# A change to a kernel

A Trainium2 kernel in raw Bass. Each change is traced through the code before it is run; then its result is given, and at the end why.

## The inputs

From the reference program:

~~~python
kernel_name = 'mk_xattn_ffn_d1_seqx_r8_d5d75f'
~~~

The reference program's inputs, by name, type and shape:

~~~text
x: float32 [8, 56, 128]
ctx_1024: float32 [8, 1500, 128]
L0_xattn_Wq: float32 [128, 1024]
L0_xattn_Wk: float32 [128, 1024]
L0_xattn_Wv: float32 [128, 1024]
L0_xattn_Wo: float32 [1024, 128]
L0_ffn_phi_w: float32 [2048, 128]
L0_ffn_phi_b: float32 [2048]
L0_ffn_expert_w: float32 [64, 128, 128]
L0_ffn_expert_b: float32 [64, 128]
~~~

## The kernel

This version passes the check below. Parts that the changes do not touch are left out, as marked.

~~~python
from contextlib import ExitStack
import concourse.bass as bass
from concourse import mybir
F32 = mybir.dt.float32
F32R = mybir.dt.float32r
ALU = mybir.AluOpType
ACT = mybir.ActivationFunctionType
AX = mybir.AxisListType
def xattn_softmoe_kernel(
    nc: bass.Bass,
    x: bass.AP,
    ctx_1024: bass.AP,
# ... lines 13 to 21 left out
):
    B, T, D = x.shape
    M = ctx_1024.shape[1]
    INNER = Wq.shape[1]
    DH = 64
    HEADS = INNER // DH
    ROWS = HEADS * T
    NT = ROWS // 128
    NC = 12
    CK = M // NC
    KB = 3
    KW = M // KB
    CPB = NC // KB
    PAIRS = B // 2
    PT = 2 * T
    TOK = B * T
    EPS = 1e-5
    SCALE = DH ** -0.5
    N_EXP, _, H = expert_w.shape
# ... lines 41 to 44 left out
    NQ = TOK // PT
    LC = SLOTS // 512
    BW = 256
# ... lines 48 to 51 left out
    NP = 5
    PLACES = ((0, 1, 2, 3, 4, 0, 1), (3, 4, 0, 1, 2, 3, 4))
# ... lines 54 to 57 left out
    with ExitStack() as ctx:
        def sem(name):
            return ctx.enter_context(nc.semaphore(name))
# ... lines 61 to 63 left out
        turned = ctx.enter_context(nc.psum_tensor("turned", [128, 2, 512], F32))
        acc = ctx.enter_context(nc.psum_tensor("acc", [128, 512], F32))
        misc = ctx.enter_context(nc.psum_tensor("misc", [128, 2, 512], F32))
        ident = sb("ident", [128, 128])
        zero = sb("zero", [128, 1])
        neghalf = sb("neghalf", [128, NQ])
        x_sb = sb("x_sb", [PT, NQ, D])
        b_hl = sb("b_hl", [128, BW], F32R)
        pick = sb("pick", [128, BR], F32R)
        x2n = sb("x2n", [PT, NQ, D])
        lnbuf = sb("lnbuf", [PT, NQ, 6])
        lnmv = sb("lnmv", [PT, NQ, 2])
        lnvar = sb("lnvar", [PT, NQ])
        lnrs = sb("lnrs", [PT, NQ])
        place = [(nc.sbuf_base + 63) // 64 * 64]
        def at(name, shape, dt, address):
            return nc.alloc_sbuf_tensor_at(name, shape, dt, offset=address)
# ... lines 81 to 85 left out
        def take(name, shape, dt=F32):
            address = place[0]
            place[0] += (nbytes(shape) + 31) // 32 * 32
            return at(name, shape, dt, address), address
        pT_h, pT_h_at = take("pT_h", [128, NP, NC, 128], F32R)
        pT_l, pT_l_at = take("pT_l", [128, NP, NC, 128], F32R)
        TILE = nbytes([1, NC, 128])
        prob0, prob_at = take("prob0", [128, M])
        prob = [prob0, take("prob1", [128, M])[0]]
        ctx_nh0, n0_at = take("ctx_nh0", [CK, NC, D], F32R)
        ctx_nl0, _ = take("ctx_nl0", [CK, NC, D], F32R)
        ctx_nh1, n1_at = take("ctx_nh1", [CK, NC, D], F32R)
        ctx_nl1, _ = take("ctx_nl1", [CK, NC, D], F32R)
# ... lines 99 to 105 left out
        wqk, wqk_at = take("wqk", [D, HEADS, D])
# ... lines 107 to 109 left out
        ctx_raw, raw_at = take("ctx_raw", [CK, NC, D])
# ... lines 111 to 116 left out
        xnT, xnT_at = take("xnT", [D, TOK])
        x2nT = yT = xnT
        small, _ = take("small", [128, 36])
        bankmax = small[:, 0:2 * KB].rearrange("p (u k) -> p u k", u=2)
# ... lines 121 to 126 left out
        _, stat0_at = take("stat0", [PT, 96])
        _, stat1_at = take("stat1", [PT, 96])
        assert place[0] <= nc.sbuf_usable_end
        KB4 = 4096
        wq_sb = at("wq_sb", [D, INNER], F32, pT_h_at)
# ... lines 132 to 138 stand in the diff
        AHEAD = (6, 7, 2, 3, 4, 5)
        QKB = nbytes([1, HEADS, T])
        NA = T * len(AHEAD)
        ahead = at("ahead", [D, len(AHEAD), HEADS, T], F32, qk_raw_at - 3 * QKB)
        assert qk_raw_at - 3 * QKB >= wqk_at
        wqk_h = at("wqk_h", [D, HEADS, D], F32R, phi_at)
        wqk_l = at("wqk_l", [D, HEADS, D], F32R, disp0_at)
        xa_h = at("xa_h", [D, NA], F32R, phiT_at)
        xa_l = at("xa_l", [D, NA], F32R, phiT_at + 4 * NA)
        SPLIT_Q = NQ // 2
        phi_h = [at(f"phi_h{c}", [D, 512], F32R, raw_at + 2048 * c if c < 3 else qk_raw_at) for c in range(LC)]
        phi_l = at("phi_l", [D, SLOTS], F32R, phiT_at)
        x2h = at("x2h", [D, SPLIT_Q, PT], F32R, xnT_at + 4 * PT * SPLIT_Q)
        x2l = at("x2l", [D, SPLIT_Q, PT], F32R, xnT_at)
        KB8 = 8192
        phi_sb = at("phi_sb", [128, NS, D], F32, phi_at)
        b_raw = at("b_raw", [128, BW], F32, logit1_at + 2 * QKB)
        logit = [logit0, logit1, at("logit2", [PT, SLOTS], F32, t0_at), at("logit3", [PT, SLOTS], F32, t1_at + KB8)]
        disp = [disp0, at("disp1", [PT, SLOTS], F32, wqk_at), at("disp2", [PT, SLOTS], F32, n0_at),
                at("disp3", [PT, SLOTS], F32, t1_at)]
        comb = logit
        stats_at = [stat0_at, stat1_at, t0_at + KB8, t0_at + KB8 + 384]
        dmax = [at(f"dmax{q}", [PT, N_EXP], F32, stats_at[q]) for q in range(NQ)]
        dsum = dmax
        cmax = [at(f"cmax{q}", [PT, P_SLOT], F32, stats_at[q] + 256) for q in range(NQ)]
        csum = cmax
        combT = at("combT", [128, NS, TOK], F32, pT_h_at)
        ew = at("ew", [D, N_EXP, H], F32, pT_l_at)
        eb = at("eb", [128, NS, H], F32, prob_at + 2048)
        xt = at("xt", [128, NS, D], F32, disp0_at)
        xtT = at("xtT", [128, NS, 128], F32, wqk_at)
        yt = at("yt", [128, NS, H], F32, t0_at)
        out_sb = at("out_sb", [PT, NQ, D], F32, oT_at + 2048)
        xt_st = at("xt_st", [128, NS, 6], F32, rbc_at)
        xt_mv = at("xt_mv", [128, NS, 2], F32, rbc_at + 384)
        xt_var = at("xt_var", [128, NS], F32, rbc_at + 512)
# ... lines 175 to 182 stand in the diff
        ln_stat = sem("ln_stat")
        ln_mv = sem("ln_mv")
        ln_var = sem("ln_var")
        ln_rs = sem("ln_rs")
        xn_ready = sem("xn_ready")
        xnT_pe = sem("xnT_pe")
        xnT_dve = sem("xnT_dve")
# ... lines 190 to 196 stand in the diff
        ctxT_pe = sem("ctxT_pe")
        ctxT_hi = sem("ctxT_hi")
        ctxT_lo = sem("ctxT_lo")
        qk_pe = sem("qk_pe")
        qk_hi = sem("qk_hi")
        qk_lo = sem("qk_lo")
        qk_cp = sem("qk_cp")
        wqk_hi = sem("wqk_hi")
        wqk_lo = sem("wqk_lo")
# ... lines 206 to 286 left out
        ctx_v = ctx_1024.rearrange("b (p j) d -> b p j d", j=NC)
        x_v = x.rearrange("(q b) t d -> (b t) q d", b=2)
        out_v = out.rearrange("(q b) t d -> (b t) q d", b=2)
        S0, S1, S2, T0, T1, ACC, M0, M1 = range(8)
        def bank(k):
            return [scores[:, 0, :], scores[:, 1, :], scores[:, 2, :], turned[:, 0, :],
                    turned[:, 1, :], acc[:, :], misc[:, 0, :], misc[:, 1, :]][k]
        RING = (T0, T1, S1, S2)
        LOGIT_BANKS = ((M0, M0, M1, M0), (M0, M0, M1, M0), (M0, M1, M0, M1), RING)
        SLOT_BANKS = (S0, ACC, M1, M0)
        def blocks4(ap, w=128):
            return ap[:, 0:4 * w].rearrange("p (h c) -> p h c", h=4)
        def rounds_of_qk(t):
            return min(4, -(-(-(-128 * (t + 1) // T)) // 4))
        LAST = PAIRS - 1
        HALF = SLOTS // 2
# ... lines 303 to 319 stand in the diff
                sp.wait_ge(ctxT_pe, KB * b)
                sp.wait_ge(ctx_nat, b)
                sp.dma_start(ctx_raw[:, :, :], ctx_v[b]).then_inc(ctx_in, 16)
            def spread_rden(n, a, grp):
                t0, t1 = GROUPS[grp]
                w = t1 - t0
                row = rden_row[grp].rearrange("r t -> (r t)")[0:128 * w]
                sp.wait_ge(rden_dve, n)
                sp.dma_start(row.rearrange("(r t) -> r t", t=w), rden[:, a * NT + t0:a * NT + t1]).then_inc(rden_out, 16)
                sp.wait_ge(rden_out, 16 * n)
                wait(sp, oT_dve, n - 1)
                sp.dma_start(rbc[:, 0:128 * w], row.partition_broadcast(128)).then_inc(rbc_in, 16)
            load_ctx(1)
            sp.wait_ge(bias_zero, 1)
            for p in (0, 32):
                sp.dma_start(b_raw[p:p + BR, :], phi_b.rearrange("(c e) -> c e", c=BR)).then_inc(bias_in, 16)
            for b in range(B):
# ... lines 337 to 342 left out
                if b == 1:
                    sp.wait_ge(ahead_pe, HEADS)
                    sp.dma_start(phi_sb[:, :, :], phi_w.rearrange("(k p) d -> p k d", p=128)).then_inc(phi_in, 16)
            sp.wait_ge(turned_pe, KB * B * NT)
            eb_v = expert_b.rearrange("(k n) h -> n k h", n=EPT)
            for n in range(EPT):
                sp.dma_start(eb[n * P_SLOT:(n + 1) * P_SLOT, :, :],
                             eb_v[n].partition_broadcast(P_SLOT)).then_inc(eb_in, 16)
            sp.wait_ge(pv_pe, NG * B)
            sp.dma_start(ew[:, :, :], expert_w.rearrange("n d h -> d n h")).then_inc(ew_in, 16)
            for part, (q0, q1) in enumerate(PARTS):
                sp.wait_ge(out_dve, part + 1)
                sp.dma_start(out_v[:, q0:q1, :], out_sb[:, q0:q1, :]).then_inc(stored, 16)
            sp.wait_ge(stored, 16 * len(PARTS))
        @block.gpsimd
        def _(pool):
            gp = nc.gpsimd
            gp.memset(ident[:, :], 0.0).then_inc(zeroed, 1)
            gp.memset(zero[:, :], 0.0).then_inc(zeroed, 1)
            gp.memset(neghalf[:, :], -0.5).then_inc(zeroed, 1)
            pool.wait_ge(zeroed, 3)
            gp.affine_select(out=ident[:, :], in_=ident[:, :], compare_op=ALU.not_equal,
                             fill=1.0, base=0, pattern=[[-1, 128]],
                             channel_multiplier=1).then_inc(ident_ready, 1)
            pool.wait_ge(ident_ready, 1)
# ... lines 368 to 376 stand in the diff
                gp.tensor_tensor(ctx_nh[a][:, :, :].rearrange("p j d -> p (j d)"),
                                 ctx_raw[:, :, :].rearrange("p j d -> p (j d)"),
                                 zero[0:CK, :].broadcast_to([CK, NC * D]), ALU.add).then_inc(nat_hi, 1)
                pool.wait_ge(nat_hi, b + 1)
                gp.tensor_tensor(ctx_nl[a][:, :, :], ctx_raw[:, :, :],
                                 ctx_nh[a][:, :, :].bitcast(F32), ALU.subtract).then_inc(ctx_nat, 1)
            def split_qk(b):
                a = b % 2
                if b == 1:
                    pool.wait_ge(qk_lo, 4)
                    pool.wait_ge(qk_cp, 4)
                    raw = qk_raw[:, :, :]
                else:
                    pool.wait_ge(ahead_act, HEADS)
                    pool.wait_ge(scores_pe, KB * NT * (b - 1))
                    raw = ahead[:, AHEAD.index(b), :, :]
                gp.tensor_tensor(qk_h[a][:, :, :], raw, zero[:, :].unsqueeze(2).broadcast_to([D, HEADS, T]),
                                 ALU.add).then_inc(qkb_hi, 1)
                pool.wait_ge(qkb_hi, b)
# ... lines 396 to 412 stand in the diff
                                 ALU.subtract).then_inc(xa_lo, 1)
            def split_phi():
                pool.wait_ge(x2n_dve, SPLIT_Q + 1)
                pool.wait_ge(logit_pe, LC * SPLIT_Q)
                pool.wait_ge(nat_hi, B)
                pool.wait_ge(ctx_nat, B)
                pool.wait_ge(ctxT_pe, KB * B)
                for c in range(LC):
                    cols = slice(512 * c, 512 * c + 512)
                    gp.tensor_tensor(phi_h[c][:, :], phiT[:, cols], zero[:, :].broadcast_to([D, 512]),
                                     ALU.add).then_inc(phi_hi, 1)
                for c in range(LC):
                    cols = slice(512 * c, 512 * c + 512)
                    pool.wait_ge(phi_hi, c + 1)
                    gp.tensor_tensor(phi_l[:, cols], phiT[:, cols], phi_h[c][:, :].bitcast(F32),
                                     ALU.subtract).then_inc(phi_lo, 1)
            def root(n, q0, q1):
                pool.wait_ge(ln_var, n + 1)
                gp.tensor_tensor(lnrs[:, q0:q1], lnvar[:, q0:q1], neghalf[0:PT, q0:q1],
                                 ALU.pow).then_inc(ln_rs, 1)
            def by_expert(ap):
                return ap[:, :].rearrange("p (n s) -> p n s", n=N_EXP)
            def dispatch_shift(q):
# ... lines 436 to 438 left out
                gp.tensor_tensor(by_expert(disp[q]), by_expert(logit[q]),
                                 dmax[q][:, :].unsqueeze(2).broadcast_to([PT, N_EXP, P_SLOT]),
                                 ALU.subtract).then_inc(dsub_pool, 1)
            def dispatch_scale(q):
                pool.wait_ge(drec_dve, q + 1)
                gp.tensor_tensor(by_expert(disp[q]), by_expert(disp[q]),
                                 dsum[q][:, :].unsqueeze(2).broadcast_to([PT, N_EXP, P_SLOT]),
                                 ALU.mult).then_inc(disp_pool, 1)
            def combine_scale(q):
                pool.wait_ge(crec_dve, q + 1)
                gp.tensor_tensor(by_expert(comb[q]), by_expert(comb[q]),
                                 csum[q][:, :].unsqueeze(1).broadcast_to([PT, N_EXP, P_SLOT]),
                                 ALU.mult).then_inc(comb_pool, 1)
            def combine_shift(q, n0=0, n1=N_EXP):
# ... lines 453 to 455 left out
                gp.tensor_tensor(by_expert(comb[q])[:, n0:n1, :], by_expert(logit[q])[:, n0:n1, :],
                                 cmax[q][:, :].unsqueeze(1).broadcast_to([PT, n1 - n0, P_SLOT]),
                                 ALU.subtract).then_inc(csub_pool, 1)
            def last_scale(c):
                e0, e1 = EPB * c, EPB * c + EPB
                pool.wait_ge(last_drec, c + 1)
                gp.tensor_tensor(by_expert(disp[LAST])[:, e0:e1, :], by_expert(disp[LAST])[:, e0:e1, :],
                                 dsum[LAST][:, e0:e1].unsqueeze(2).broadcast_to([PT, EPB, P_SLOT]),
                                 ALU.mult).then_inc(last_disp, 1)
            def slot_root(r):
                pool.wait_ge(mv_dve, r + 1)
                ks = slice(4 * r, 4 * r + 4)
                gp.tensor_scalar(xt_nb[:, ks], xt_mv[:, ks, 0], -1.0, None, ALU.mult)
                gp.tensor_scalar(xt_var[:, ks], xt_mv[:, ks, 1], EPS, None, ALU.add).then_inc(var_pool, 1)
                pool.wait_ge(var_pool, r + 1)
                gp.tensor_tensor(xt_rs[:, ks], xt_var[:, ks], neghalf[:, 0:4], ALU.pow).then_inc(rs_pool, 1)
                pool.wait_ge(rs_pool, r + 1)
                gp.tensor_tensor(xt_nb[:, ks], xt_nb[:, ks], xt_rs[:, ks], ALU.mult).then_inc(nb_pool, 1)
# ... lines 474 to 483 stand in the diff
            pool.wait_ge(bias_hi, 1)
            gp.tensor_tensor(b_hl[32:64, :], b_raw[32:64, :], b_hl[32:64, :].bitcast(F32),
                             ALU.subtract).then_inc(bias_lo, 1)
            pool.wait_ge(bias_lo, 1)
            split_ctx(2, 0)
# ... lines 489 to 523 left out
            combine_shift(LAST, 0, N_EXP // 2)
            slot_root(2)
            slot_root(3)
        @block.tensor
        def _(pe):
            mm = nc.tensor.matmul
# ... lines 530 to 536 stand in the diff
                    last = tr(misc[:, m, CK * c:CK * c + CK], ctx_raw[:, CPB * k + c, :], ident[0:CK, 0:CK])
                last.then_inc(ctxT_pe, 1)
            def make_qk(r, k):
                for c in range(4):
                    last = mm(bank(k)[:, PT * c:PT * c + PT], wqk[:, 4 * r + c, :],
                              xnT[:, 0:PT], start=True, stop=True)
                last.then_inc(qk_pe, 1)
            def ahead_head(h, m):
                o = misc[:, m, 0:NA]
                mm(o, wqk_h[:, h, :], xa_h[:, :], start=True, stop=False)
                mm(o, wqk_h[:, h, :], xa_l[:, :], start=False, stop=False)
                mm(o, wqk_l[:, h, :], xa_h[:, :], start=False, stop=True).then_inc(ahead_pe, 1)
            def turn_weight(w, half, k):
                for c in range(4):
                    j = 4 * half + c
                    last = tr(bank(k)[:, 128 * c:128 * c + 128], w[:, 128 * j:128 * j + 128], ident[:, :])
                last.then_inc(setup_pe, 1)
            def head_pairs(wT, right, r, k0, k1):
                for c in range(4):
                    j = r // 2 * 4 + c
                    first = mm(bank(k0)[:, 128 * c:128 * c + 128], wT[0:DH, j, :], right[0:DH, j, :],
                               start=True, stop=True)
                    if c == 3:
                        first.then_inc(setup_pe, 1)
                    second = mm(bank(k1)[:, 128 * c:128 * c + 128], wT[DH:128, j, :], right[DH:128, j, :],
                                start=True, stop=True)
# ... lines 563 to 590 stand in the diff
            pe.wait_ge(ctxT_lo, 1)
            turn_ctx(0, 2, 1, first=True)
            def make_scores(g, a, t):
                wait(pe, exp_act, g)
                rows = slice(128 * t, 128 * t + 128)
                hi = qk_h[a][:, :, :].rearrange("p h t -> p (h t)")[:, rows]
                lo = qk_l[a][:, :, :].rearrange("p h t -> p (h t)")[:, rows]
                for k in range(KB):
                    o = scores[:, k, 0:KW]
                    keys = slice(KW * k, KW * k + KW)
                    if g == 0:
                        pe.wait_ge(ctxT_hi, k + 1)
                    mm(o, hi, ctx_th[a][:, keys], start=True, stop=False)
# ... lines 604 to 611 stand in the diff
                wait(pe, pT_lo, KB * g + k - 1)
                if k == 0:
                    pe.wait_ge(exp_act, g + 1)
                for c in range(CPB):
                    j = CPB * k + c
                    last = tr(turned[0:CK, m, 128 * c:128 * c + 128], prob[u][:, CK * j:CK * j + CK],
                              ident[:, :])
                last.then_inc(turned_pe, 1)
            def context_product(b, grp, chunks, by_bank=False):
                a = b % 2
                t0, t1 = GROUPS[grp]
                p0 = PLACES[a][t0]
                p1 = p0 + t1 - t0
                o = acc[:, 0:128 * (t1 - t0)].rearrange("p (t r) -> p t r", r=128)
                if chunks[0] == 0:
                    if not by_bank:
                        pe.wait_ge(pT_lo, KB * (b * NT + t1))
                    pe.wait_ge(ctx_nat, b + 1)
                    wait(pe, oT_dve, NG * b + grp)
                for j in chunks:
                    if by_bank and j % CPB == 0:
                        pe.wait_ge(pT_lo, KB * (b * NT + t1 - 1) + j // CPB + 1)
                    hi, lo = pT_h[0:CK, p0:p1, j, :], pT_l[0:CK, p0:p1, j, :]
                    mm(o, ctx_nh[a][:, j, :], hi, start=(j == 0), stop=False)
                    mm(o, ctx_nh[a][:, j, :], lo, start=False, stop=False)
                    last = mm(o, ctx_nl[a][:, j, :], hi, start=False, stop=(j == NC - 1))
                if chunks[-1] == NC - 1:
                    last.then_inc(pv_pe, 1)
            def spread_last_rden():
                t0, t1 = GROUPS[2]
                for t in range(t0, t1):
                    last = tr(misc[:, 0, 128 * (t - t0):128 * (t - t0) + 128],
                              rden[:, NT + t:NT + t + 1].broadcast_to([128, 128]), ident[:, :])
                last.then_inc(rbc_pe, 1)
            def project(r):
                for h in range(8 * r, 8 * r + 8):
                    last = mm(misc[:, 1, 0:PT].rearrange("p (b t) -> p b t", b=2), wvo[:, h, :],
                              oT[:, :, h, :], start=(h == 0), stop=(h == HEADS - 1))
                return last
            def turn_phi(n, k):
                for c in range(4):
                    last = tr(bank(k)[:, 128 * c:128 * c + 128], phi_sb[:, 4 * n + c, :], ident[:, :])
                last.then_inc(phi_pe, 1)
            def turn_y(q, k):
                pe.wait_ge(y_act, q + 1)
                tr(bank(k)[0:PT, 0:D], yT[:, PT * q:PT * q + PT], ident[:, :]).then_inc(yturn_pe, 1)
            def turn_x2n(q, k):
                pe.wait_ge(x2n_dve, q + 1)
                tr(bank(k)[:, 0:PT], x2n[:, q, :], ident[0:PT, 0:PT]).then_inc(x2nT_pe, 1)
            def logits(q, c):
# ... lines 662 to 670 left out
                for e in range(512 // BW):
                    row = 512 // BW * c + e
                    last = mm(o[:, BW * e:BW * e + BW], pick[:, row:row + 1].broadcast_to([128, PT]),
                              b_hl[:, :], start=False, stop=(e == 512 // BW - 1))
                last.then_inc(logit_pe, 1)
            def mid_step(b, t):
                q = (b - 4) // 2
                if b == 1 and t == 0:
                    pe.wait_ge(wqk_lo, 1)
# ... lines 680 to 685 left out
                if b == 1 and t == 5:
                    pe.wait_ge(ctxT_lo, KB * (b + 2))
# ... lines 688 to 701 left out
            def end_step(b, t):
# ... lines 703 to 708 left out
                if 1 <= t <= 3 and b < B - 1:
                    if t > 1:
                        pe.wait_ge(ctxT_lo, KB * (b + 1) + t - 1)
# ... lines 712 to 734 left out
                if b == 2 and t == 5:
                    pe.wait_ge(ctxT_lo, KB * (b + 2))
                    turn_phi(2, M0)
                if b == 2 and t == 6:
                    pe.wait_ge(phi_cp, 3)
                    turn_phi(3, M0)
                if b in (3, 5) and t == 4:
                    pe.wait_ge(ctxT_lo, KB * (b + 2))
# ... lines 743 to 766 left out
            def share(b, t):
                if t == 0:
                    return (b - 1, 1, range(6, NC)) if b > 0 else None
                if t <= 2:
                    return (b - 1, 2, range(6 * t - 6, 6 * t)) if b > 0 else None
                if t == 6:
                    return (b, 1, range(6)) if b < B - 1 else (b, 1, range(NC))
# ... lines 774 to 776 left out
            def half(b, first=False):
                i, a = b // 2, b % 2
                for t in range(NT):
                    g = b * NT + t
                    before = g > 0
                    u = (g + 1) % 2
# ... lines 783 to 795 stand in the diff
                        turn_probs(g - 1, u, 1)
# ... lines 797 to 817 stand in the diff
                        if t == 3:
# ... lines 819 to 834 stand in the diff
                    if before:
                        turn_probs(g - 1, u, 2)
                    if part:
                        context_product(part[0], part[1], part[2][-1:])
                    if not first:
                        end_step(b, t)
            for b in range(B):
                half(b, first=(b == 0))
            def slots_in(q, r, k0=0, k1=4):
                for k in range(4 * r + k0, 4 * r + k1):
                    last = mm(bank(SLOT_BANKS[r])[:, 128 * (k % 4):128 * (k % 4) + 128],
                              disp[q][:, 128 * k:128 * k + 128], x2n[:, q, :],
                              start=(q == 0 and k % 4 == 0), stop=(q == LAST),
                              skip_group_check=True)
                if q == LAST:
                    last.then_inc(xt_pe, 1)
            def turn_comb(q):
                if q < LAST:
                    pe.wait_ge(comb_pool, q + 1)
                for r in range(4):
# ... lines 855 to 862 left out
                    for c in range(4):
                        k = 4 * r + c
                        last = tr(bank(RING[r])[:, PT * c:PT * c + PT], comb[q][:, 128 * k:128 * k + 128],
                                  ident[0:PT, 0:PT])
                    last.then_inc(combT_pe, 1)
# ... lines 868 to 874 left out
            context_product(B - 1, 2, range(CPB), by_bank=True)
            context_product(B - 1, 2, range(CPB, NC), by_bank=True)
# ... lines 877 to 909 left out
            def turn_xt(r):
                pe.wait_ge(combT_act, 8 + r + 1)
                pe.wait_ge(tanh_act, 4 * r + 4)
                for c in range(4):
                    last = tr(bank(RING[r])[:, 128 * c:128 * c + 128], xt[:, 4 * r + c, :], ident[:, :])
                last.then_inc(xtT_pe, 1)
            def experts(r):
                pe.wait_ge(xtT_act, r + 1)
                for k in range(4 * r, 4 * r + 4):
                    for e in range(EPT):
                        p = slice(P_SLOT * e, P_SLOT * e + P_SLOT)
                        last = mm(bank(SLOT_BANKS[r])[p, 128 * (k % 4):128 * (k % 4) + 128],
                                  xtT[:, k, p], ew[:, EPT * k + e, :], start=True, stop=True)
                last.then_inc(yt_pe, 1)
            def combine(part, r):
                pe.wait_ge(yt_dve, max(r, part) + 1)
                q0, q1 = PARTS[part]
                for k in range(4 * r, 4 * r + 4):
                    for q in range(q0, q1):
                        last = mm(bank(SLOT_BANKS[part])[0:PT, H * (q - q0):H * (q - q0) + H],
                                  combT[:, k, PT * q:PT * q + PT], yt[:, k, :],
                                  start=(k == 0 and q == q0), stop=(k == NS - 1), skip_group_check=True)
                if r == 3:
                    last.then_inc(y2_pe, 1)
# ... lines 934 to 951 left out
        def _(act):
            def copy_out(n, dst, k, scale=None):
                act.wait_ge(setup_pe, n)
                if scale:
                    return nc.scalar.mul(dst, blocks4(bank(k)), scale).then_inc(setup_act, 1)
                return nc.scalar.copy(dst, blocks4(bank(k))).then_inc(setup_act, 1)
            def hi_ctx(b, a, k, m):
                act.wait_ge(ctxT_pe, KB * b + (k + 1))
                nc.scalar.copy(ctx_th[a][:, KW * k:KW * k + KW], misc[:, m, 0:KW]).then_inc(ctxT_hi, 1)
            def hi_qk(r, k):
                act.wait_ge(qk_pe, r + 1)
                both = bank(k)[:, 0:4 * PT].rearrange("p (h b t) -> p b h t", h=4, b=2)
                nc.scalar.copy(qk_h[0][:, 4 * r:4 * r + 4, :], both[:, 0]).then_inc(qk_hi, 1)
            def copy_qk(r, k):
                act.wait_ge(qk_pe, r + 1)
                act.wait_ge(qk_lo, r + 1)
# ... lines 968 to 973 left out
            def hi_probs(g, u, t, k):
                act.wait_ge(turned_pe, KB * g + (k + 1))
# ... lines 976 to 990 left out
            def copy_phi(n, k):
                act.wait_ge(phi_pe, n + 1)
                nc.scalar.copy(phiT[:, 512 * n:512 * n + 512], bank(k)).then_inc(phi_cp, 1)
            def copy_x2nT(q, k):
                act.wait_ge(x2nT_pe, q + 1)
                dst = x2nT[:, PT * q:PT * q + PT] if q < SPLIT_Q else x2h[:, q - SPLIT_Q, :]
                nc.scalar.copy(dst, bank(k)[:, 0:PT]).then_inc(x2nT_act, 1)
            def copy_logits(q, c):
# ... lines 999 to 1001 left out
                nc.scalar.copy(logit[q][:, 512 * c:512 * c + 512],
                               bank(LOGIT_BANKS[q][c])[0:PT, :]).then_inc(logit_act, 1)
            def copy_combT(q):
                for r in range(4):
                    act.wait_ge(combT_pe, 4 * q + r + 1)
                    nc.scalar.copy(combT[:, 4 * r:4 * r + 4, PT * q:PT * q + PT],
                                   blocks4(bank(RING[r]), PT)).then_inc(combT_act, 1)
# ... lines 1009 to 1020 left out
            def mid_step(b, t):
# ... lines 1022 to 1033 left out
                if b in (3, 5, 7) and t == 1:
                    copy_x2nT((b - 3) // 2, M1)
# ... lines 1036 to 1039 left out
            def end_step(b, t):
# ... lines 1041 to 1051 left out
                if b == 2 and 2 <= t <= 3:
                    copy_phi(t - 2, M1)
                if b == 2 and t >= 5:
                    copy_phi(t - 3, M0)
# ... lines 1056 to 1065 left out
            def half(b, first=False):
                i, a = b // 2, b % 2
                for t in range(NT):
# ... lines 1069 to 1072 left out
                        hi_probs(g - 1, 1 - u, (t - 1) % NT, 0)
                    exp_tile(g, u, a, t)
                    mid_step(b, t)
                    if before:
                        hi_probs(g - 1, 1 - u, (t - 1) % NT, 1)
# ... lines 1078 to 1085 stand in the diff
                            copy_qk(2, M1)
                        if t == 2:
                            hi_qk(3, M0)
                            copy_out(11, wvo[:, 0:8:2, :], ACC)
                            copy_qk(3, M0)
                        if t == 3:
                            hi_ctx(1, 1, 0, 0)
                            copy_out(13, wvo[:, 8:16:2, :], ACC)
                        if t == 4:
                            hi_ctx(1, 1, 1, 1)
                        if t == 5:
                            hi_ctx(1, 1, 2, 0)
# ... lines 1098 to 1112 stand in the diff
            hi_probs(G - 1, 1, NT - 1, 0)
            hi_probs(G - 1, 1, NT - 1, 1)
            hi_probs(G - 1, 1, NT - 1, 2)
            copy_last_rbc()
            dispatch_exp(2)
# ... lines 1118 to 1121 left out
            copy_x2nT(LAST, M0)
# ... lines 1123 to 1136 left out
            def copy_xtT(r):
                act.wait_ge(xtT_pe, r + 1)
                nc.scalar.copy(xtT[:, 4 * r:4 * r + 4, :], blocks4(bank(RING[r]))).then_inc(xtT_act, 1)
# ... lines 1140 to 1150 left out
        def _(dve):
            v = nc.vector
            def layernorm(n, src, q0, q1):
                for q in range(q0, q1):
# ... lines 1155 to 1157 left out
                for q in range(q0, q1):
                    s = v.bn_aggr(lnmv[:, q, :], lnbuf[:, q, :])
                s.then_inc(ln_mv, 1)
                dve.wait_ge(ln_mv, n + 1)
                v.tensor_scalar_add(lnvar[:, q0:q1], lnmv[:, q0:q1, 1], EPS).then_inc(ln_var, 1)
            def layernorm_apply(n, src, dst, q0, q1, done):
                dve.wait_ge(ln_rs, n + 1)
                for q in range(q0, q1):
                    s = v.tensor_scalar(dst[:, q, :], src[:, q, :], lnmv[:, q, 0:1], lnrs[:, q:q + 1],
                                        ALU.subtract, ALU.mult)
                s.then_inc(done, 1)
# ... lines 1169 to 1172 left out
            def copy_out(n, dst, k, scale=None):
                dve.wait_ge(setup_pe, n)
                if scale:
                    return v.tensor_scalar(dst, blocks4(bank(k)), scale, None, ALU.mult).then_inc(setup_dve, 1)
                return v.tensor_copy(dst, blocks4(bank(k))).then_inc(setup_dve, 1)
            def lo_ctx(b, a, k, m):
                dve.wait_ge(ctxT_hi, KB * b + (k + 1))
                cols = slice(KW * k, KW * k + KW)
                v.tensor_tensor(ctx_tl[a][:, cols], misc[:, m, 0:KW], ctx_th[a][:, cols].bitcast(F32),
                                ALU.subtract).then_inc(ctxT_lo, 1)
            def lo_qk(r, k):
                dve.wait_ge(qk_hi, r + 1)
                both = bank(k)[:, 0:4 * PT].rearrange("p (h b t) -> p b h t", h=4, b=2)
                hs = slice(4 * r, 4 * r + 4)
                v.tensor_tensor(qk_l[0][:, hs, :], both[:, 0], qk_h[0][:, hs, :].bitcast(F32),
                                ALU.subtract).then_inc(qk_lo, 1)
            def row_max(g, u):
                for k in range(KB):
                    dve.wait_ge(scores_pe, KB * g + (k + 1))
# ... lines 1192 to 1196 left out
            def lo_probs(g, u, t, k):
                dve.wait_ge(pT_hi, KB * g + (k + 1))
                dst = slice(CPB * k, CPB * k + CPB)
                place = PLACES[g // NT % 2][t]
                v.tensor_tensor(pT_l[0:CK, place, dst, :],
                                turned[0:CK, (KB * u + k) % 2, :].rearrange("p (c r) -> p c r", c=CPB),
                                pT_h[0:CK, place, dst, :].bitcast(F32), ALU.subtract).then_inc(pT_lo, 1)
# ... lines 1204 to 1208 left out
            def normalise(b, grp):
# ... lines 1210 to 1221 left out
                v.tensor_tensor(oT_cols[:, a, 128 * t0:128 * t1].rearrange("p (t r) -> p t r", t=w),
                                acc[:, 0:128 * w].rearrange("p (t r) -> p t r", t=w), scale,
                                ALU.mult).then_inc(oT_dve, 1)
            def residual(q):
                dve.wait_ge(yturn_pe, q + 1)
                v.tensor_tensor(x_sb[:, q, :], x_sb[:, q, :], misc[0:PT, 1, 0:D], ALU.add).then_inc(x1_dve, 1)
                dve.wait_ge(x1_dve, q + 1)
                layernorm(q + 2, x_sb, q, q + 1)
            def lo_x2nT(q, k):
                dve.wait_ge(x2nT_act, q + 1)
                v.tensor_tensor(x2l[:, q - SPLIT_Q, :], bank(k)[:, 0:PT], x2h[:, q - SPLIT_Q, :].bitcast(F32),
                                ALU.subtract).then_inc(x2l_dve, 1)
# ... lines 1234 to 1280 left out
            def last_shift(c):
# ... lines 1282 to 1285 left out
                v.tensor_tensor(dp, lg, mx.unsqueeze(2).broadcast_to([PT, EPB, P_SLOT]),
                                ALU.subtract).then_inc(last_dsub, 1)
# ... lines 1288 to 1293 left out
            def ffn_step(b, t):
# ... lines 1295 to 1309 left out
                if (b, t) == (7, 1):
                    lo_x2nT(2, M1)
# ... lines 1312 to 1320 left out
            def half(b, first=False):
                i, a = b // 2, b % 2
                for t in range(NT):
                    g = b * NT + t
                    u = g % 2
                    if t == 1 and not first:
                        normalise(b - 1, 1)
                    if t == 3 and not first:
# ... lines 1329 to 1334 left out
                    if t == 0 and not first:
# ... lines 1336 to 1340 left out
                    if 2 <= t <= 4 and b < B - 1 and not first:
                        lo_ctx(b + 1, 1 - a, t - 2, 0)
                    ffn_step(b, t)
                    if first and t == 1:
                        copy_out(10, wvT[:, 4:8, :], M0)
                    if first and t == 2:
                        copy_out(12, wvo[:, 1:8:2, :], M1)
                    if first and t == 3:
# ... lines 1349 to 1373 stand in the diff
            for b in range(B):
                half(b, first=(b == 0))
            G = B * NT
            invert(B - 1, 2)
            lo_probs(G - 1, 1, NT - 1, 0)
# ... lines 1379 to 1386 left out
            layernorm_apply(NQ + 1, x_sb, x2n, LAST, NQ, x2n_dve)
            lo_x2nT(LAST, M0)
            def slot_stats(r):
                ks = slice(4 * r, 4 * r + 4)
                dve.wait_ge(xt_pe, r + 1)
                v.tensor_scalar(xt[:, ks, :], blocks4(bank(SLOT_BANKS[r])), -33000.0, 65000.0,
# ... lines 1393 to 1401 left out
            def add_expert_bias(r):
                dve.wait_ge(yt_pe, r + 1)
                v.tensor_tensor(yt[:, 4 * r:4 * r + 4, :], blocks4(bank(SLOT_BANKS[r])),
                                eb[:, 4 * r:4 * r + 4, :], ALU.add).then_inc(yt_dve, 1)
            def combine_shift_upper(q):
                half_n = slice(N_EXP // 2, N_EXP)
                dve.wait_ge(cmax_dve, q + 1)
                v.tensor_tensor(by_expert(comb[q][:, :])[:, half_n, :], by_expert(logit[q][:, :])[:, half_n, :],
                                cmax[q][:, :].unsqueeze(1).broadcast_to([PT, N_EXP // 2, P_SLOT]),
                                ALU.subtract).then_inc(csub_dve, 1)
            def combine_scale_quarter(q, r):
                dve.wait_ge(crec_dve, q + 1)
                part = by_expert(comb[q][:, QUARTER * r:QUARTER * r + QUARTER])
                v.tensor_tensor(part, part, csum[q][:, :].unsqueeze(1).broadcast_to([PT, N_EXP // 4, P_SLOT]),
                                ALU.mult).then_inc(comb_dve, 1)
# ... lines 1417 to 1465 left out
~~~

## The check

Each version is built for the chip and then run in the instruction-level simulator with its race detector on. The run must end, and the outputs must be finite and agree with the reference within bounds. A version can fail by a data race, a semaphore race, a deadlock, NaN or inf, wrong values, a read of memory that it has not written, or a refusal by the build. The simulator fills memory that was never written with NaN and refuses most reads of bytes that still belong to an earlier tile. The race detector takes semaphore waits and drains, with what follows from them, as order. Queue order serves between TensorE's matmuls and transposes, except in the row-tile case below; on another engine it does not order a compute instruction's write after an earlier compute instruction's read, whatever the distance. It also counts as data races, when nothing orders them, two engines on one PSUM bank and 32-partition quadrant, reads included; two matmuls from different row tiles of one tiling mode into one bank and quadrant; and two Pool instructions in which different Q7 cores both read or both write the same 16 partitions, the cores being counted from each operand's start partition. A wait on an engine's compute instruction covers its earlier compute instructions. Most reads of SBUF or PSUM bytes last written under another tensor's name are refused, padding included.

## Change 1, to the kernel above

~~~diff
--- before.py
+++ after.py
@@ -132,7 +132,7 @@
         wk_sb = at("wk_sb", [D, INNER], F32, pT_h_at + KB4)
         wqT = at("wqT", [128, HEADS // 2, D], F32, pT_h_at + 2 * KB4)
         wkT = at("wkT", [128, HEADS // 2, D], F32, pT_h_at + 3 * KB4)
-        xn = at("xn", [PT, NQ, D], F32, pT_h_at + 4 * KB4)
+        xn = x2n
         wv_sb = at("wv_sb", [D, INNER], F32, pT_h_at + 3 * TILE)
         wo_sb = at("wo_sb", [128, HEADS // 2, D], F32, pT_h_at + 3 * TILE + KB4)
         wvT = at("wvT", [128, HEADS // 2, D], F32, pT_h_at + 3 * TILE + 2 * KB4)
@@ -175,8 +175,8 @@
         xt_rs = at("xt_rs", [128, NS], F32, rbc_at + 576)
         xt_nb = at("xt_nb", [128, NS], F32, rbc_at + 640)
         x_in = sem("x_in")
-        wq_in = sem("wq_in")
-        wk_in = sem("wk_in")
+        wq_in = [sem(f"wq_in{n}") for n in range(2)]
+        wk_in = [sem(f"wk_in{n}") for n in range(2)]
         wvo_in = sem("wvo_in")
         zeroed = sem("zeroed")
         ident_ready = sem("ident_ready")
@@ -190,7 +190,8 @@
         setup_pe = sem("setup_pe")
         setup_act = sem("setup_act")
         setup_dve = sem("setup_dve")
-        ctx0_in = [sem(f"ctx0_in{n}") for n in range(2)]
+        ctx0_in = [sem(f"ctx0_in{k}") for k in range(KB)]
+        ctx0_rest_in = sem("ctx0_rest_in")
         ctx_in = sem("ctx_in")
         ctx_nat = sem("ctx_nat")
         nat_hi = sem("nat_hi")
@@ -303,17 +304,21 @@
         QUARTER = SLOTS // 4
         EPB = N_EXP // LC
         PARTS = ((0, LAST), (LAST, NQ))
-        ROW_PARTS = ((0, 112), (112, CK))
-        CTX0_PARTS = ((0, CPB), (CPB, NC))
+        ROWS0 = 112
+        HW = INNER // 2
         block = ctx.enter_context(nc.Block())
         @block.sync
         def _(sp):
             sp.dma_start(x_sb[:, :, :], x_v).then_inc(x_in, 16)
-            sp.dma_start(wq_sb[:, :], Wq).then_inc(wq_in, 16)
-            sp.dma_start(wk_sb[:, :], Wk).then_inc(wk_in, 16)
-            for n, (j0, j1) in enumerate(CTX0_PARTS):
-                for p0, p1 in ROW_PARTS:
-                    sp.dma_start(ctx_raw[p0:p1, j0:j1, :], ctx_v[0][p0:p1, j0:j1, :]).then_inc(ctx0_in[n], 16)
+            sp.dma_start(wq_sb[:, 0:HW], Wq[:, 0:HW]).then_inc(wq_in[0], 16)
+            sp.dma_start(wk_sb[:, 0:HW], Wk[:, 0:HW]).then_inc(wk_in[0], 16)
+            sp.dma_start(ctx_raw[ROWS0:CK, :, :], ctx_v[0][ROWS0:CK, :, :]).then_inc(ctx0_rest_in, 16)
+            for k in range(KB):
+                chunks = slice(CPB * k, CPB * k + CPB)
+                sp.dma_start(ctx_raw[0:ROWS0, chunks, :], ctx_v[0][0:ROWS0, chunks, :]).then_inc(ctx0_in[k], 16)
+            sp.dma_start(wq_sb[:, HW:INNER], Wq[:, HW:INNER]).then_inc(wq_in[1], 16)
+            sp.dma_start(wk_sb[:, HW:INNER], Wk[:, HW:INNER]).then_inc(wk_in[1], 16)
+            sp.wait_ge(ctx0_in[KB - 1], 16)
             sp.dma_start(wv_sb[:, :], Wv).then_inc(wvo_in, 16)
             sp.dma_start(wo_sb[:, :, :], Wo.rearrange("(j p) n -> p j n", p=128)).then_inc(wvo_in, 16)
             def load_ctx(b):
@@ -368,9 +373,9 @@
             gp.tensor_tensor(pick[:, :], ident[:, 0:BR], ident[:, 32:32 + BR], ALU.add).then_inc(pick_ready, 1)
             def split_ctx(b, a, first=False):
                 if first:
-                    pool.wait_ge(xn_ready, 2)
-                    for n in range(len(CTX0_PARTS)):
-                        pool.wait_ge(ctx0_in[n], 16 * len(ROW_PARTS))
+                    pool.wait_ge(ctx0_rest_in, 16)
+                    for k in range(KB):
+                        pool.wait_ge(ctx0_in[k], 16)
                 else:
                     pool.wait_ge(ctx_in, 16 * b)
                 wait(pool, pv_pe, NG * (b - 1))
@@ -396,17 +401,18 @@
                 gp.tensor_tensor(qk_l[a][:, :, :], raw, qk_h[a][:, :, :].bitcast(F32),
                                  ALU.subtract).then_inc(qkb_lo, 1)
             def split_weights():
-                pool.wait_ge(setup_act, 5)
-                pool.wait_ge(setup_dve, 3)
-                pool.wait_ge(xnT_dve, 1)
+                pool.wait_ge(setup_act, 4)
+                pool.wait_ge(setup_dve, 4)
                 gp.tensor_tensor(wqk_h[:, :, :], wqk[:, :, :], zero[:, :].unsqueeze(2).broadcast_to([D, HEADS, D]),
                                  ALU.add).then_inc(wqk_hi, 1)
+                pool.wait_ge(wqk_hi, 1)
+                gp.tensor_tensor(wqk_l[:, :, :], wqk[:, :, :], wqk_h[:, :, :].bitcast(F32),
+                                 ALU.subtract).then_inc(wqk_lo, 1)
+            def split_xa():
+                pool.wait_ge(xnT_dve, 2)
                 gp.tensor_tensor(xa_h[:, 0:PT], xnT[:, 3 * PT:4 * PT], zero[:, :].broadcast_to([D, PT]), ALU.add)
                 gp.tensor_tensor(xa_h[:, PT:NA], xnT[:, PT:3 * PT], zero[:, :].broadcast_to([D, 2 * PT]),
                                  ALU.add).then_inc(xa_hi, 1)
-                pool.wait_ge(wqk_hi, 1)
-                gp.tensor_tensor(wqk_l[:, :, :], wqk[:, :, :], wqk_h[:, :, :].bitcast(F32),
-                                 ALU.subtract).then_inc(wqk_lo, 1)
                 pool.wait_ge(xa_hi, 1)
                 gp.tensor_tensor(xa_l[:, 0:PT], xnT[:, 3 * PT:4 * PT], xa_h[:, 0:PT].bitcast(F32), ALU.subtract)
                 gp.tensor_tensor(xa_l[:, PT:NA], xnT[:, PT:3 * PT], xa_h[:, PT:NA].bitcast(F32),
@@ -474,10 +480,16 @@
             gp.memset(b_raw[:, :], 0.0).then_inc(bias_zero, 1)
             root(0, 0, 1)
             root(1, 1, NQ)
+            pool.wait_ge(ln_rs, 2)
+            for q in range(1, NQ):
+                last = gp.tensor_scalar(xn[:, q, :], x_sb[:, q, :], lnmv[:, q, 0:1], lnrs[:, q:q + 1],
+                                        ALU.subtract, ALU.mult)
+            last.then_inc(xn_ready, 1)
             split_ctx(0, 0, first=True)
             split_qk(1)
             split_weights()
             split_ctx(1, 1)
+            split_xa()
             pool.wait_ge(bias_in, 32)
             gp.tensor_tensor(b_hl[:, :], b_raw[:, :], zero[:, :].broadcast_to([128, BW]),
                              ALU.add).then_inc(bias_hi, 1)
@@ -530,7 +542,8 @@
             tr = nc.tensor.transpose
             def turn_ctx(b, k, m, first=False):
                 if first:
-                    pe.wait_ge(ctx0_in[min(k, 1)], 16 * len(ROW_PARTS))
+                    pe.wait_ge(ctx0_rest_in, 16)
+                    pe.wait_ge(ctx0_in[k], 16)
                 else:
                     pe.wait_ge(ctx_in, 16 * b)
                 for c in range(CPB):
@@ -563,28 +576,26 @@
                 second.then_inc(setup_pe, 1)
             def keep_busy(n):
                 for _ in range(n):
-                    mm(bank(ACC)[:, :].rearrange("p (c r) -> p c r", c=4), ident[:, :],
-                       ident[:, :].unsqueeze(1).broadcast_to([128, 4, 128]), start=True, stop=True)
-            def turn_xn(q0, q1):
+                    mm(bank(ACC)[:, 0:256].rearrange("p (c r) -> p c r", c=2), ident[:, :],
+                       ident[:, :].unsqueeze(1).broadcast_to([128, 2, 128]), start=True, stop=True)
+            def turn_xn(q0, q1, k):
                 for q in range(q0, q1):
-                    last = tr(bank(ACC)[:, PT * q:PT * q + PT], xn[:, q, :], ident[0:PT, 0:PT])
+                    last = tr(bank(k)[:, PT * (q - q0):PT * (q - q0) + PT], xn[:, q, :], ident[0:PT, 0:PT])
                 last.then_inc(xnT_pe, 1)
             pe.wait_ge(ident_ready, 1)
-            keep_busy(2)
-            pe.wait_ge(wq_in, 16)
+            keep_busy(3)
+            pe.wait_ge(wq_in[0], 16)
             turn_weight(wq_sb, 0, S0)
-            turn_weight(wq_sb, 1, S1)
-            pe.wait_ge(xn_ready, 2)
-            turn_xn(0, NQ)
-            pe.wait_ge(wk_in, 16)
+            pe.wait_ge(wk_in[0], 16)
             turn_weight(wk_sb, 0, S2)
-            turn_weight(wk_sb, 1, T0)
+            pe.wait_ge(xn_ready, 1)
+            turn_xn(0, 1, ACC)
             turn_ctx(0, 0, 1, first=True)
-            pe.wait_ge(setup_act, 3)
+            pe.wait_ge(setup_act, 1)
             pe.wait_ge(setup_dve, 1)
-            head_pairs(wqT, wkT, 0, T1, S0)
+            head_pairs(wqT, wkT, 0, T1, S1)
             turn_ctx(0, 1, 0, first=True)
-            pe.wait_ge(setup_act, 4)
+            pe.wait_ge(setup_act, 2)
             pe.wait_ge(setup_dve, 2)
             pe.wait_ge(xnT_dve, 1)
             make_qk(0, ACC)
@@ -604,8 +615,8 @@
                     if g == 0:
                         pe.wait_ge(ctxT_lo, k + 1)
                     mm(o, hi, ctx_tl[a][:, keys], start=False, stop=False)
-                    if g == 0:
-                        pe.wait_ge(qk_lo, 1)
+                    if g <= 1:
+                        pe.wait_ge(qk_lo, g + 1)
                     mm(o, lo, ctx_th[a][:, keys], start=False, stop=True).then_inc(scores_pe, 1)
             def turn_probs(g, u, k):
                 m = (KB * u + k) % 2
@@ -783,13 +794,13 @@
                     if t == 0 and b > 0:
                         pe.wait_ge(ctxT_lo, KB * (b + 1))
                         pe.wait_ge(qkb_lo, b)
-                    if g == 0:
-                        pe.wait_ge(qk_hi, 1)
+                    if g <= 1:
+                        pe.wait_ge(qk_hi, g + 1)
                     elif b == 0:
                         pe.wait_ge(qk_lo, rounds_of_qk(t))
                     make_scores(g, a, t)
                     if g == 1:
-                        pe.wait_ge(setup_act, 5)
+                        pe.wait_ge(setup_act, 3)
                         pe.wait_ge(setup_dve, 3)
                     if before:
                         turn_probs(g - 1, u, 0)
@@ -797,21 +808,29 @@
                     mid_step(b, t)
                     if first:
                         if t == 0:
+                            pe.wait_ge(wq_in[1], 16)
+                            turn_weight(wq_sb, 1, T0)
+                            pe.wait_ge(wk_in[1], 16)
+                            turn_weight(wk_sb, 1, T1)
                             make_qk(1, M0)
-                            head_pairs(wqT, wkT, 2, T0, T1)
-                        if t == 1:
                             pe.wait_ge(qk_lo, 1)
                             pe.wait_ge(qk_cp, 1)
+                            pe.wait_ge(setup_act, 3)
+                            pe.wait_ge(setup_dve, 3)
+                            head_pairs(wqT, wkT, 2, ACC, M1)
+                        if t == 1:
                             pe.wait_ge(wvo_in, 32)
+                            pe.wait_ge(setup_act, 4)
                             turn_weight(wv_sb, 0, ACC)
                             pe.wait_ge(qk_lo, 2)
                             pe.wait_ge(qk_cp, 2)
                             turn_weight(wv_sb, 1, M0)
+                            pe.wait_ge(setup_dve, 4)
                             make_qk(2, M1)
                         if t == 2:
-                            pe.wait_ge(setup_dve, 4)
+                            pe.wait_ge(setup_dve, 5)
                             make_qk(3, M0)
-                            pe.wait_ge(setup_act, 6)
+                            pe.wait_ge(setup_act, 5)
                             pe.wait_ge(qk_lo, 3)
                             pe.wait_ge(qk_cp, 3)
                             head_pairs(wvT, wo_sb, 0, ACC, M1)
@@ -819,16 +838,20 @@
                             pe.wait_ge(qk_lo, 4)
                             pe.wait_ge(qk_cp, 4)
                             turn_ctx(1, 0, 0)
-                            pe.wait_ge(setup_act, 7)
-                            pe.wait_ge(setup_dve, 5)
+                            pe.wait_ge(setup_act, 6)
+                            pe.wait_ge(setup_dve, 6)
                             head_pairs(wvT, wo_sb, 2, ACC, M1)
                         if t == 4:
-                            pe.wait_ge(setup_dve, 6)
+                            pe.wait_ge(setup_dve, 7)
                             turn_ctx(1, 1, 1)
-                            pe.wait_ge(setup_act, 8)
+                            pe.wait_ge(setup_act, 7)
                         if t == 5:
                             pe.wait_ge(ctxT_lo, KB + 1)
                             turn_ctx(1, 2, 0)
+                        if t == 6:
+                            pe.wait_ge(ctxT_lo, KB + 2)
+                            pe.wait_ge(xn_ready, 2)
+                            turn_xn(1, NQ, M1)
                     part = share(b, t)
                     if part:
                         context_product(part[0], part[1], part[2][0:-1])
@@ -1078,8 +1101,9 @@
                         hi_probs(g - 1, 1 - u, (t - 1) % NT, 2)
                     if first:
                         if t == 0:
+                            hi_qk(1, M0)
+                            copy_out(7, wqk[:, 8:16:2, :], ACC, SCALE)
                             copy_qk(1, M0)
-                            copy_out(7, wqk[:, 8:16:2, :], T0, SCALE)
                         if t == 1:
                             hi_qk(2, M1)
                             copy_out(9, wvT[:, 0:4, :], ACC)
@@ -1098,15 +1122,13 @@
                     else:
                         end_step(b, t)
             copy_out(1, wqT[:, 0:4, :], S0)
-            copy_out(2, wqT[:, 4:8, :], S1)
-            copy_out(3, wkT[:, 0:4, :], S2)
             hi_ctx(0, 0, 0, 1)
-            copy_out(5, wqk[:, 0:8:2, :], T1, SCALE)
+            copy_out(3, wqk[:, 0:8:2, :], T1, SCALE)
             hi_ctx(0, 0, 1, 0)
             hi_qk(0, ACC)
             hi_ctx(0, 0, 2, 1)
             copy_qk(0, ACC)
-            hi_qk(1, M0)
+            copy_out(5, wqT[:, 4:8, :], T0)
             for b in range(B):
                 half(b, first=(b == 0))
             G = B * NT
@@ -1349,25 +1371,27 @@
                         copy_out(14, wvo[:, 9:16:2, :], M1)
                     if first and t >= 4:
                         lo_ctx(1, 1, t - 4, t % 2)
+                    if first and t == 6:
+                        copy_xnT(1, NQ, M1)
                     if g > 0:
                         lo_probs(g - 1, 1 - u, (t - 1) % NT, 1)
                         lo_probs(g - 1, 1 - u, (t - 1) % NT, 2)
                     if first:
                         if t == 0:
+                            copy_out(6, wkT[:, 4:8, :], T1)
                             lo_qk(1, M0)
-                            copy_out(8, wqk[:, 9:16:2, :], T1, SCALE)
+                            copy_out(8, wqk[:, 9:16:2, :], M1, SCALE)
                         if t == 1:
                             lo_qk(2, M1)
                         if t == 2:
                             lo_qk(3, M0)
-            def copy_xnT(q0, q1):
-                dve.wait_ge(xnT_pe, 1)
-                v.tensor_copy(xnT[:, PT * q0:PT * q1], bank(ACC)[:, PT * q0:PT * q1]).then_inc(xnT_dve, 1)
-            layernorm_apply(1, x_sb, xn, 1, NQ, xn_ready)
-            copy_xnT(0, NQ)
-            copy_out(4, wkT[:, 4:8, :], T0)
-            copy_out(6, wqk[:, 1:8:2, :], S0, SCALE)
+            def copy_xnT(q0, q1, k):
+                dve.wait_ge(xnT_pe, 2 if q0 else 1)
+                v.tensor_copy(xnT[:, PT * q0:PT * q1], bank(k)[:, 0:PT * (q1 - q0)]).then_inc(xnT_dve, 1)
+            copy_out(2, wkT[:, 0:4, :], S2)
+            copy_xnT(0, 1, ACC)
             lo_ctx(0, 0, 0, 1)
+            copy_out(4, wqk[:, 1:8:2, :], S1, SCALE)
             lo_ctx(0, 0, 1, 0)
             lo_qk(0, ACC)
             lo_ctx(0, 0, 2, 1)
~~~

### Trace

1. Hunks in order.
- `xn = x2n` replaces a tensor at `pT_h_at + 4*KB4`.
- `wq_in` and `wk_in` become lists, and `ctx0_in` now has `KB` semaphores; `ctx0_rest_in` is new.
- SP loads Wq and Wk by halves and ctx 0 by chunk groups, then waits on `ctx0_in[2]` before Wv and Wo.
- Pool: `split_ctx` waits change, `split_weights` gets new counts, `split_xa` is split off, and three `tensor_scalar` write `xn[:, 1:4]` and increment `xn_ready`.
- PE: new prologue, with banks S0, S2, ACC, T1, S1; second weight halves in T0 and T1; second head pairs in ACC and M1; `turn_xn(1, NQ, M1)` at t = 6.
- `qk_hi`/`qk_lo` waits for g <= 1.
- ACT and DVE copies are renumbered; `copy_xnT(1, NQ, M1)` is at t = 6.

2. Setup counts.
- `setup_pe`: 1 wq half 0 (S0), 2 wk half 0 (S2), 3 and 4 head pairs (T1, S1), 5 wq half 1 (T0), 6 wk half 1 (T1), 7 and 8 head pairs (ACC, M1), 9 ACC, 10 M0, 11/12 and 13/14 ACC/M1.
- ACT copies 1, 3, 5, 7, 9, 11, 13 give `setup_act` 1 to 7.
- DVE copies 2, 4, 6, 8, 10, 12, 14 give `setup_dve` 1 to 7.
- Every copy's bank matches its producer, and `split_weights` waiting for 4 and 4 covers copies 3, 4, 7 and 8, hence all of `wqk`.

3. Prologue banks. Is ACC free for `make_qk(0, ACC)`? `pe.wait_ge(xnT_dve, 1)` follows the DVE copy out of ACC. Scores write S0, S1, S2: their readers are ACT copy 1, DVE copy 4 and DVE copy 2, and PE has waited `setup_act` 2 and `setup_dve` 2. `turn_ctx(0, 2, 1)` reuses M1 after `ctxT_lo` 1. These close.

4. First tile, t = 0. T0 has no earlier user. T1 was read by ACT copy 3, covered by `setup_act` 2. `make_qk(1, M0)` follows `make_scores(0)`, which waited `ctxT_lo` 3, so M0 and M1 are both free. Before ACC is rewritten, `qk_lo` 1 and `qk_cp` 1 are waited. At t = 1, `setup_act` 4 frees ACC, `qk_lo`/`qk_cp` 2 free M0, and `setup_dve` 4 frees M1. `turn_probs(0, ...)` into `turned` follows `setup_act` 3 and `setup_dve` 3, which are the T0 and T1 reads. The Trainium skill's PSUM page demands separation by bank and quadrant, and each hand-over has a semaphore. The head pairs put row tile 0 and row tile 64 in different banks each time.

5. Can t = 0 lock? PE waits `setup_act` 3 (ACT copy 5, ahead of `half`) and `setup_dve` 3 (DVE copy 6, needing only `setup_pe` 6). ACT then runs `hi_qk(1)`, copy 7 and `copy_qk(1)`; DVE runs copy 6, `lo_qk(1)` and copy 8. `lo_qk(1)` needs `qk_hi` 2, which comes before ACT copy 7. No cycle appears. For g = 1 the rows reach head 4, so two rounds are needed; `qk_hi` 2 and then `qk_lo` 2 supply them.

6. SBUF overlays. `wq_sb` and `wk_sb` occupy the first 8192 bytes of `pT_h`; `hi_probs(0)` writes place 0, bytes 0 to 6144. Both second-half transposes precede `turn_probs(0, ...)` on PE, and ACT waits `turned_pe`. Place 1 covers the rest of `wk_sb` and most of `wqT`, place 2 `wkT`; both are read by t = 0. Wv starts at 18432, beyond all of these. Closed.

7. ctx 0 loads: rows 112 to CK have one semaphore, each chunk group its own, each waited at 16. No two in-flight DMAs share a count here, as the Trainium skill's DMA page asks. `wvo_in` still carries two DMAs and is waited at the full 32.

8. Pool `tensor_scalar` reads `x_sb`, `lnmv` and `lnrs`. `root(1)` waited `ln_var` 2, which covers DVE's `lnmv` and, through DVE's use of `x_sb`, the load. `ln_rs` 2 covers its own `lnrs`. All operands start at partition 0 in SBUF, so each Q7 core stays in its own slice. Later writes of `x2n`, `lnmv` and `lnrs` come behind `copy_xnT(1, ...)`, since DVE waits `xnT_pe` 2, hence PE, hence `xn_ready` 2.

9. `xn_ready` now has two incrementing engines. `layernorm_apply(n, src, dst, ...)` on DVE for part 0 must raise it once; Pool raises it once for parts 1 to 3. PE uses `pe.wait_ge(xn_ready, 1)` to read `xn[:, 0]`. Could Pool's increment meet that wait? If DVE issues part 0's apply before the second part's statistics, `ln_var` 2 comes after it on DVE, Pool's wait on `ln_var` covers it, and the increments are ordered. If the second statistics come first, the increments are unordered and the wait is a semaphore race. The deciding lines 1169 to 1172 are left out; the printed lines settle neither order.

10. t = 6. M1 was last used by `turn_ctx(1, 1, 1)`, released by `lo_ctx(1, 1, 1, 1)`, whose count is KB + 2; PE waits that. Three transposes take 336 fp32 columns of 512. DVE runs `copy_xnT` before `lo_probs(5, ..., 1)`; PE reaches `turn_xn` after `turn_probs(5, ..., 1)`, needing only `pT_lo` 15, reached in the previous trip. No lock.

11. The next M1 user is presumably `ahead_head` in b = 1. It reads `xa_l`, whose `xa_lo` follows `xnT_dve` 2, so a wait on `xa_lo` orders the bank as well. That wait lies in lines 680 to 685, left out; the passing code needs it too, because `wqk_lo` came before `xa_l` there. `split_xa` behind `split_ctx(1, 1)` waits on nothing that needs `xa`.

12. Weighing. Banks, counts, overlays and progress hold in the printed lines. The riskiest new access is PE's read of `xn[:, 0]` under the shared `xn_ready`: it is closed if DVE's part 0 apply precedes `ln_var` 2, and otherwise fails first as a semaphore race. No printed line establishes the fault, so a narrow pass is forecast, with a semaphore race as the main alternative.

Verdict before the run: it passes the check (chance of passing: 54 in 100).

### Result

The version failed with a semaphore race.

~~~text
SemaphoreRace: Pool (I-312) increments semaphore 112:xn_ready from 1 to 2 and is not ordered after PE (I-512)'s wait for it >= 1, which can be met by DVE (I-4497) (incremented it to 1) and also by this update: on hardware the wait may pass after either.
~~~

## Trying a fix

Step 9 found this. PE (I-512) waits for `xn_ready` >= 1, meant for DVE (I-4497); Pool (I-312), the last `tensor_scalar`, increments it without order against either. Ordering Pool's increment after DVE's suffices, and keeps every count as it stands.

~~~diff
--- before.py
+++ after.py
@@ -482,4 +482,5 @@
             root(1, 1, NQ)
             pool.wait_ge(ln_rs, 2)
+            pool.wait_ge(xn_ready, 1)
             for q in range(1, NQ):
                 last = gp.tensor_scalar(xn[:, q, :], x_sb[:, q, :], lnmv[:, q, 0:1], lnrs[:, q:q + 1],
~~~

Pool's new wait can be met only by DVE's increment, since Pool's own comes behind it. Its increment to 2 is then ordered after the one that PE's wait counts, so that wait has one meaning. DVE's part 0 apply should need only `ln_rs` 1, given by `root(0, 0, 1)`, so no cycle is expected, although the call is left out. The main risk is a fault elsewhere in the large change that this race hid. Chance of passing: 85 in 100.

The patched version passed the check.

The pass confirms that ordering Pool's increment after DVE's ends the race (not run on a chip). The patch cures the fault: the wait for 1 cannot be met by Pool. It gives up the overlap of Pool's three `tensor_scalar` with DVE's part 0 apply, whose data they do not need; a semaphore of Pool's own would keep it. The forecast guessed at the left-out apply call; the run shows no deadlock there.

## Why change 1 failed

A wait for at least a count is safe from an uncounted increment ordered after the wait, or after the increments that it counted. Before the change, the printed wait in front of `turn_xn` asked for 2, and the removed part 1 call raised `xn_ready` on DVE.

On hardware, if Pool came first, PE could transpose `xn[:, 0, :]` before DVE had written it (not run).

The trace in hindsight. Step 9 found the place, asked the right question, "Could Pool's increment meet that wait?", and gave the right test: DVE's part 0 apply before `ln_var` 2 would order the increments. The failure shows that this order does not hold, for a wait on `ln_var` covers DVE's earlier instructions.

The printed Pool sequence from `root(1, 1, NQ)` to `then_inc` contains no wait on PE or on `xn_ready`. With two engines and a threshold of 1 out of a total of 2, that made the race the safer forecast. Step 12 draws a pass from "No printed line establishes the fault", though no printed line gives the order that a pass needs.

Step 6 has a harmless slip: place 1 spans bytes 6144 to 12288 and so covers all of `wqT` (8192 to 12288), not "most of" it.

To carry over. When a change moves one of a semaphore's increments to another engine and a wait asks for less than the total, check that the moved increment is ordered after that wait or after the increments that it counts, or give it a semaphore of its own.
